# Shared-expert path and routing schedule: h2 scratch kept token-major and turned on reload, W2 low halves split on Pool, logits/count/place steps re-timed inside `work()`

A Trainium2 kernel in raw Bass, reviewed for correctness before it was run.

## The reference

~~~python
import numpy as np
import jax
import jax.numpy as jnp
def _softmax(x, axis=-1):
    return jax.nn.softmax(x, axis=axis)
def _gelu(x):
    return jax.nn.gelu(x, approximate=True)
def _silu(x):
    return jax.nn.silu(x)
def _sigmoid(x):
    return jax.nn.sigmoid(x)
def _layernorm(x, axis=-1, eps=1e-05):
    m = jnp.mean(x, axis=axis, keepdims=True)
    v = jnp.var(x, axis=axis, keepdims=True)
    return (x - m) / jnp.sqrt(v + eps)
def _scatter_add(tgt, idx, src, axis=0):
    return tgt.at[idx].add(src)
def _segment_sum(src, seg, n):
    return jax.ops.segment_sum(src, seg, n)
kernel_name = 'mk_sandwich_d1_jaxref_r4_44d4f3'
def setup_inputs(seed: int=0):
    np.random.seed(seed)
    _w = jnp.asarray
    def _L0_attn_setup():
        import jax, jax.numpy as jnp
        import numpy as np
        import math
        HIDDEN = 512
        NUM_HEADS = 16
        HEAD_DIM = HIDDEN // NUM_HEADS
        BATCH = 2
        SEQ = 1024
        BLOCK = 128
        TOPK = 64
        NEG = -1000000000.0
        def _split_heads(x):
            n, t, _ = x.shape
            return x.reshape(n, t, NUM_HEADS, HEAD_DIM).transpose(0, 2, 1, 3)
        def _local_attention(q, k, v):
            n, h, t, d = q.shape
            nb = t // BLOCK
            half = BLOCK // 2
            qb = q.reshape(n, h, nb, BLOCK, d)
            win = jnp.arange(nb)[:, None] * BLOCK - half + jnp.arange(2 * BLOCK)[None, :]
            valid = (win >= 0) & (win < t)
            winc = jnp.clip(win, 0, t - 1)
            kb = k[:, :, winc, :]
            vb = v[:, :, winc, :]
            scores = jnp.einsum('nhbqd,nhbkd->nhbqk', qb, kb) / math.sqrt(d)
            scores = jnp.where(valid[None, None, :, None, :], scores, NEG)
            probs = jax.nn.softmax(scores, axis=-1)
            ctx = jnp.einsum('nhbqk,nhbkd->nhbqd', probs, vb)
            return ctx.reshape(n, h, t, d)
        def _global_index(q):
            n, h, t, d = q.shape
            norm = jnp.linalg.norm(q, axis=-1)
            _, top_idx = jax.lax.top_k(norm, TOPK - 2)
            bos = jnp.zeros((n, h, 1), jnp.int32)
            eos = jnp.full((n, h, 1), t - 1, jnp.int32)
            return jnp.concatenate([bos, top_idx.astype(jnp.int32), eos], axis=-1)
        key = jax.random.key(seed)
        ks = jax.random.split(key, 7)
        s = 1.0 / math.sqrt(HIDDEN)
        return {'hidden_states': jax.random.normal(ks[0], (BATCH, SEQ, HIDDEN), jnp.float32), 'Wq': jax.random.normal(ks[1], (HIDDEN, HIDDEN), jnp.float32) * s, 'bq': jnp.zeros((HIDDEN,), jnp.float32), 'Wk': jax.random.normal(ks[2], (HIDDEN, HIDDEN), jnp.float32) * s, 'bk': jnp.zeros((HIDDEN,), jnp.float32), 'Wv': jax.random.normal(ks[3], (HIDDEN, HIDDEN), jnp.float32) * s, 'bv': jnp.zeros((HIDDEN,), jnp.float32)}
    _L0_attn_in = _L0_attn_setup()
    def _L0_ffn_setup():
        import jax, jax.numpy as jnp
        import numpy as np
        B, S, D = (4, 512, 512)
        E = 8
        H = 704
        CAP_F = 1.0
        def _moe(x, Wg, W1, W3, W2, sw1, sw3, sw2):
            b, sl, d = x.shape
            T = b * sl
            C = int(CAP_F * T / E)
            xt = x.reshape(T, d)
            probs = jax.nn.softmax(xt @ Wg, axis=-1)
            eidx = jnp.argmax(probs, axis=-1)
            gate = jnp.take_along_axis(probs, eidx[:, None], 1)[:, 0]
            oh = jax.nn.one_hot(eidx, E, dtype=jnp.int32)
            pos = (jnp.cumsum(oh, axis=0) * oh).sum(-1) - 1
            keep = pos < C
            flat = jnp.where(keep, eidx * C + pos, E * C)
            xd = jnp.zeros((E * C, d), x.dtype).at[flat].set(xt, mode='drop')
            xd = xd.reshape(E, C, d)
            h = jax.nn.silu(jnp.einsum('ecd,edh->ech', xd, W1)) * jnp.einsum('ecd,edh->ech', xd, W3)
            oe = jnp.einsum('ech,ehd->ecd', h, W2).reshape(E * C, d)
            out = jnp.take(oe, jnp.minimum(flat, E * C - 1), axis=0)
            out = out * (gate * keep.astype(x.dtype))[:, None]
            shared = jax.nn.silu(xt @ sw1) * (xt @ sw3) @ sw2
            return (out + shared).reshape(b, sl, d)
        key = jax.random.key(seed)
        ks = jax.random.split(key, 8)
        s = lambda fan: 1.0 / np.sqrt(fan)
        return {'x': jax.random.normal(ks[0], (B, S, D), jnp.float32), 'Wg': jax.random.normal(ks[1], (D, E), jnp.float32) * s(D), 'W1': jax.random.normal(ks[2], (E, D, H), jnp.float32) * s(D), 'W3': jax.random.normal(ks[3], (E, D, H), jnp.float32) * s(D), 'W2': jax.random.normal(ks[4], (E, H, D), jnp.float32) * s(H), 'sw1': jax.random.normal(ks[5], (D, H), jnp.float32) * s(D), 'sw3': jax.random.normal(ks[6], (D, H), jnp.float32) * s(D), 'sw2': jax.random.normal(ks[7], (H, D), jnp.float32) * s(H)}
    _L0_ffn_in = _L0_ffn_setup()
    _d = {'L0_attn_hidden_states': _L0_attn_in['hidden_states'], 'L0_attn_Wq': _L0_attn_in['Wq'], 'L0_attn_bq': _L0_attn_in['bq'], 'L0_attn_Wk': _L0_attn_in['Wk'], 'L0_attn_bk': _L0_attn_in['bk'], 'L0_attn_Wv': _L0_attn_in['Wv'], 'L0_attn_bv': _L0_attn_in['bv'], 'L0_ffn_Wg': _L0_ffn_in['Wg'], 'L0_ffn_W1': _L0_ffn_in['W1'], 'L0_ffn_W3': _L0_ffn_in['W3'], 'L0_ffn_W2': _L0_ffn_in['W2'], 'L0_ffn_sw1': _L0_ffn_in['sw1'], 'L0_ffn_sw3': _L0_ffn_in['sw3'], 'L0_ffn_sw2': _L0_ffn_in['sw2']}
    _x0 = _d['L0_attn_hidden_states']
    _d['L0_attn_hidden_states'] = jax.random.normal(jax.random.fold_in(jax.random.key(seed), 1), (2, 1024, 512), dtype=_x0.dtype)
    del _x0
    return _d
def reference(L0_attn_hidden_states, L0_attn_Wq, L0_attn_bq, L0_attn_Wk, L0_attn_bk, L0_attn_Wv, L0_attn_bv, L0_ffn_Wg, L0_ffn_W1, L0_ffn_W3, L0_ffn_W2, L0_ffn_sw1, L0_ffn_sw3, L0_ffn_sw2):
    def _L0_attn_ref(hidden_states, Wq, bq, Wk, bk, Wv, bv):
        import jax, jax.numpy as jnp
        import numpy as np
        import math
        HIDDEN = 512
        NUM_HEADS = 16
        HEAD_DIM = HIDDEN // NUM_HEADS
        BATCH = 2
        SEQ = 1024
        BLOCK = 128
        TOPK = 64
        NEG = -1000000000.0
        def _split_heads(x):
            n, t, _ = x.shape
            return x.reshape(n, t, NUM_HEADS, HEAD_DIM).transpose(0, 2, 1, 3)
        def _local_attention(q, k, v):
            n, h, t, d = q.shape
            nb = t // BLOCK
            half = BLOCK // 2
            qb = q.reshape(n, h, nb, BLOCK, d)
            win = jnp.arange(nb)[:, None] * BLOCK - half + jnp.arange(2 * BLOCK)[None, :]
            valid = (win >= 0) & (win < t)
            winc = jnp.clip(win, 0, t - 1)
            kb = k[:, :, winc, :]
            vb = v[:, :, winc, :]
            scores = jnp.einsum('nhbqd,nhbkd->nhbqk', qb, kb) / math.sqrt(d)
            scores = jnp.where(valid[None, None, :, None, :], scores, NEG)
            probs = jax.nn.softmax(scores, axis=-1)
            ctx = jnp.einsum('nhbqk,nhbkd->nhbqd', probs, vb)
            return ctx.reshape(n, h, t, d)
        def _global_index(q):
            n, h, t, d = q.shape
            norm = jnp.linalg.norm(q, axis=-1)
            _, top_idx = jax.lax.top_k(norm, TOPK - 2)
            bos = jnp.zeros((n, h, 1), jnp.int32)
            eos = jnp.full((n, h, 1), t - 1, jnp.int32)
            return jnp.concatenate([bos, top_idx.astype(jnp.int32), eos], axis=-1)
        q = _split_heads(hidden_states @ Wq + bq)
        k = _split_heads(hidden_states @ Wk + bk)
        v = _split_heads(hidden_states @ Wv + bv)
        n, h, t, d = q.shape
        ctx = _local_attention(q, k, v)
        idx = _global_index(q)
        qg = jnp.take_along_axis(q, idx[..., None], axis=-2)
        g_scores = jnp.einsum('nhqd,nhkd->nhqk', qg, k) / math.sqrt(d)
        g_probs = jax.nn.softmax(g_scores, axis=-1)
        g_ctx = jnp.einsum('nhqk,nhkd->nhqd', g_probs, v)
        bn = jnp.arange(n)[:, None, None]
        bh = jnp.arange(h)[None, :, None]
        ctx = ctx.at[bn, bh, idx].set(g_ctx)
        out = ctx.transpose(0, 2, 1, 3).reshape(n, t, h * d)
        return out
    def _L0_ffn_ref(x, Wg, W1, W3, W2, sw1, sw3, sw2):
        import jax, jax.numpy as jnp
        import numpy as np
        B, S, D = (4, 512, 512)
        E = 8
        H = 704
        CAP_F = 1.0
        def _moe(x, Wg, W1, W3, W2, sw1, sw3, sw2):
            b, sl, d = x.shape
            T = b * sl
            C = int(CAP_F * T / E)
            xt = x.reshape(T, d)
            probs = jax.nn.softmax(xt @ Wg, axis=-1)
            eidx = jnp.argmax(probs, axis=-1)
            gate = jnp.take_along_axis(probs, eidx[:, None], 1)[:, 0]
            oh = jax.nn.one_hot(eidx, E, dtype=jnp.int32)
            pos = (jnp.cumsum(oh, axis=0) * oh).sum(-1) - 1
            keep = pos < C
            flat = jnp.where(keep, eidx * C + pos, E * C)
            xd = jnp.zeros((E * C, d), x.dtype).at[flat].set(xt, mode='drop')
            xd = xd.reshape(E, C, d)
            h = jax.nn.silu(jnp.einsum('ecd,edh->ech', xd, W1)) * jnp.einsum('ecd,edh->ech', xd, W3)
            oe = jnp.einsum('ech,ehd->ecd', h, W2).reshape(E * C, d)
            out = jnp.take(oe, jnp.minimum(flat, E * C - 1), axis=0)
            out = out * (gate * keep.astype(x.dtype))[:, None]
            shared = jax.nn.silu(xt @ sw1) * (xt @ sw3) @ sw2
            return (out + shared).reshape(b, sl, d)
        return _moe(x, Wg, W1, W3, W2, sw1, sw3, sw2)
    x = L0_attn_hidden_states
    x = x + _layernorm(_L0_attn_ref(_layernorm(x, axis=-1), L0_attn_Wq, L0_attn_bq, L0_attn_Wk, L0_attn_bk, L0_attn_Wv, L0_attn_bv), axis=-1)
    x = x + _layernorm(_L0_ffn_ref(_layernorm(x, axis=-1), L0_ffn_Wg, L0_ffn_W1, L0_ffn_W3, L0_ffn_W2, L0_ffn_sw1, L0_ffn_sw3, L0_ffn_sw2), axis=-1)
    return x
_drawn_inputs = setup_inputs
def setup_inputs(seed=0):
    import zlib
    import numpy as np
    out = dict(_drawn_inputs(seed))
    spreads = {'L0_attn_bq': (0.0, 0.1), 'L0_attn_bk': (0.0, 0.1), 'L0_attn_bv': (0.0, 0.1)}
    factors = {}
    for name, (base, spread) in spreads.items():
        noise = np.random.default_rng([zlib.crc32(name.encode()), seed]).standard_normal(out[name].shape)
        drawn = base * np.exp(spread * noise) if base else spread * noise
        out[name] = jnp.asarray(drawn.astype(out[name].dtype))
    for name, factor in factors.items():
        out[name] = (out[name] * factor).astype(out[name].dtype)
    return out
~~~

## The kernel before

This version passed the check below.

Parts that the change does not touch are left out, as marked.

~~~python
from contextlib import ExitStack
import concourse.bass as bass
from concourse import mybir
ALU = mybir.AluOpType
ACT = mybir.ActivationFunctionType
AXX = mybir.AxisListType.X
F32 = mybir.dt.float32
F32R = mybir.dt.float32r
BF16 = mybir.dt.bfloat16
U32 = mybir.dt.uint32
P = 128
T = 2048
SEQ = 1024
D = 512
HEADS = 16
HD = 32
NB = 8
E = 8
H = 704
CAP = 256
TOP = 62
EPS = 1e-5
SCALE = HD ** -0.5
FAR = 4096.0
FAR_ROW = 1048576.0
VW = 2 * HD + 4
OB = 64
# ... lines 28 to 47 left out
class Queues:
    def __init__(self, sems):
        self.q = {e: [] for e in ("pe", "dve", "act", "pool", "sp")}
        self.sem = sems
        self.count = {e: 0 for e in sems}
    def do(self, e, fn, after=(), mark=True):
        inc = None
        out = None
# ... lines 56 to 60 left out
        return out
    def dma(self, e, slot, fn, after=()):
        m = slot.next()
        self.q[e].append((tuple(after), fn, (slot.sem, 16)))
# ... lines 65 to 79 left out
def sandwich(nc, x, wq, bq, wk, bk, wv, bv, wg, w1, w3, w2, s1, s3, s2, out):
    xf = x.rearrange("b t d -> (b t) d")
    outf = out.rearrange("b t d -> (b t) d")
    qd = nc.dram_tensor("scr_q", (2, D, T), F32, kind="Internal").ap()
    kd = nc.dram_tensor("scr_k", (2, D, T), F32, kind="Internal").ap()
    vd = nc.dram_tensor("scr_v", (T, HEADS // 2 * VW), F32, kind="Internal").ap()
    qtok = nc.dram_tensor("scr_qtok", (T, D), F32, kind="Internal").ap()
    ctxd = nc.dram_tensor("scr_ctx", (T, D), F32, kind="Internal").ap()
    x1d = nc.dram_tensor("scr_x1", (T, D), F32, kind="Internal").ap()
    shd = nc.dram_tensor("scr_sh", (T, D), F32, kind="Internal").ap()
    xdd = nc.dram_tensor("scr_xd", (E * CAP, D), F32, kind="Internal").ap()
    h2d = nc.dram_tensor("scr_h2", (T // 2, D), F32, kind="Internal").ap()
    oed = nc.dram_tensor("scr_oe", (E * CAP, D), F32, kind="Internal").ap()
    qrows = qtok.rearrange("t (h d) -> (t h) d", d=HD)
    crows = ctxd.rearrange("t (h d) -> (t h) d", d=HD)
    with ExitStack() as top:
        sems = {e: top.enter_context(nc.semaphore(f"s_{e}")) for e in ("pe", "dve", "act", "pool")}
        Q = Queues(sems)
        do, dma = Q.do, Q.dma
        names = iter(range(1000))
        def slot():
            return Slot(top.enter_context(nc.semaphore(f"d{next(names)}")))
        def sb(stack, name, shape, dt=F32):
            return stack.enter_context(nc.sbuf_tensor(name, shape, dt))
        banks = [top.enter_context(nc.psum_tensor(f"bank{i}", [P, 512], F32)) for i in range(4)]
        wide = top.enter_context(nc.psum_tensor("wide", [P, 1024], F32))
        wide2 = top.enter_context(nc.psum_tensor("wide2", [P, 1024], F32))
        banks += [wide2[:, 0:512], wide2[:, 512:1024]]
        def f(ap):
            return ap.bitcast(F32)
        def copy(e, dst, src, after):
            if e == "act":
                return do(e, lambda g: g.activation(dst, src, ACT.Copy), after)
            return do(e, lambda g: g.tensor_copy(dst, src), after)
        def tt(dst, a, b, op, after, e="dve"):
            return do(e, lambda g: g.tensor_tensor(dst, a, b, op), after)
        def ts(dst, a, s1_, s2_, op0, op1, after, e="dve"):
            if op1 is None:
                return do(e, lambda g: g.tensor_scalar(dst, a, s1_, None, op0), after)
            return do(e, lambda g: g.tensor_scalar(dst, a, s1_, s2_, op0, op1), after)
        def act(dst, src, fn, after, **kw):
            return do("act", lambda g: g.activation(dst, src, fn, **kw), after)
        def red(dst, src, op, after):
            return do("dve", lambda g: g.tensor_reduce(dst, src, AXX, op), after)
        def mm(ps, a, b, start, stop, after=(), mark=False):
            return do("pe", lambda g: g.matmul(ps, a, b, start=start, stop=stop, skip_group_check=True),
                      after, mark=mark)
        def tr(ps, a, idn, after=(), mark=False):
            return do("pe", lambda g: g.transpose(ps, a, idn), after, mark=mark)
        def split(hi, lo, src, e_hi, after):
            a = copy(e_hi, hi, src, after)
            b = tt(lo, src, f(hi), ALU.subtract, list(after) + [a])
# ... lines 132 to 141 left out
        FG = sb(top, "FG", [P, 16], U32)
        GK = sb(top, "GK", [P, 16])
        GC = sb(top, "GC", [P, 16, HD])
        ISC = sb(top, "ISC", [P, 2, 8], U32)
        rb = sb(top, "R13", [P, 4, 2 * H])
        r2 = sb(top, "R2", [P, 6, D])
        CXB = [sb(top, f"CX{i}", [P, D]) for i in range(3)]
        XXB = [sb(top, f"XX{i}", [P, D]) for i in range(5)]
        STC = Ring([sb(top, f"STC{i}", [P, 16]) for i in range(4)])
        WQK = [[sb(top, f"W{a}{h}", [P, 4, D], F32R) for h in "HL"] for a in "QK"]
# ... lines 152 to 156 left out
        IG = sb(early, "IG", [P, 2, 8], U32)
        G = sb(early, "G", [P, 16, HD])
        QS0 = [sb(early, f"QSe{i}", [97, SEQ], F32R) for i in range(2)]
        KS0 = [sb(early, f"KSe{i}", [97, SEQ], F32R) for i in range(2)]
        GS = [sb(early, f"GS{i}", [P, 96], F32R) for i in range(2)]
        GT = [sb(early, f"GT{i}", [96, 192], F32R) for i in range(2)]
        twice = sb(early, "twice", [P, 64])
        VS0 = [sb(early, "VSe", [P, 9, 2 * VW])]
        MX = Ring([sb(early, f"MX{i}", [P, 72]) for i in range(4)])
        MR = Ring([sb(early, f"MR{i}", [NB, P], F32R) for i in range(4)])
        W_ = Ring([wide, wide2])
# ... lines 168 to 175 left out
        NRM = [sb(early, f"NRM{b}", [16, SEQ]) for b in range(2)]
        TV = [sb(early, f"TV{b}", [16, 64]) for b in range(2)]
        TI = [sb(early, f"TI{b}", [16, 64], U32) for b in range(2)]
        IDF = [sb(early, f"IDF{b}", [16, 64]) for b in range(2)]
        FD = [sb(early, "FD", [16, 2, 64])] * 2
        FS = [sb(early, "FS", [16, 2, 64])] * 2
        EQ = [sb(early, "EQ", [16, 2, 64])] * 2
        RC = sb(early, "RC", [16, 2])
# ... lines 184 to 215 left out
        def load_bias():
# ... lines 217 to 221 left out
            dma("sp", cs, lambda g: g.dma_start(wgs[:, :, :], wg.rearrange("(k p) e -> p k e", p=P)))
        def norm_scale(src, st, after):
            a = do("dve", lambda g: g.bn_stats(st[:, 8:14], src), after)
            a = do("dve", lambda g: g.bn_aggr(st[:, 0:2], st[:, 8:14]), [a])
# ... lines 226 to 261 left out
        QS = Ring(QS0, [slot() for _ in QS0])
        KS = Ring(KS0, [slot() for _ in KS0])
        VS = Ring(VS0, [slot() for _ in VS0])
# ... lines 265 to 356 left out
        with ExitStack() as st:
# ... lines 358 to 362 left out
            WHL = WQK + [[sb(st, f"WV{h}", [P, 4, D], F32R) for h in "HL"]]
# ... lines 364 to 366 left out
            HT = Ring([sb(st, f"HT{i}", [P, 2, 4, 512], F32R) for i in range(2)])
# ... lines 368 to 403 left out
            def split_w(n, c):
# ... lines 405 to 408 left out
                m_w[n, c] = s
            def split_wv(k, e_lo):
                a = copy("act", WHL[2][0][:, k, :], wv_raw[:, k, :], [m_wv[k]])
                b = tt(WHL[2][1][:, k, :], wv_raw[:, k, :], f(WHL[2][0][:, k, :]), ALU.subtract, [a, m_wv[k]], e=e_lo)
# ... lines 413 to 621 left out
            def topk_part(b, r, part):
                N_, V_, I_ = NRM[b], TV[b], TI[b]
# ... lines 624 to 725 left out
        CX = Ring(CXB, [slot() for _ in CXB], first=fence)
        XX = Ring(XXB, [slot() for _ in XXB], first=fence)
# ... lines 728 to 739 left out
        def h_mean(t):
            if t + 2 < 16 and t + 2 != SEQ // P:
                load_tile(t + 2)
            ci, cb, mc, xi, xb, mx_ = loads[t]
            si, sb_, sf = STC.take()
            hs[t] = dict(si=si, sb=sb_, m_r=norm_scale(cb[:, :], sb_, [mc] + sf))
        def h_x1(t):
            ci, cb, mc, xi, xb, mx_ = loads[t]
            d = hs[t]
            sb_ = d["sb"]
            m_n = ts(cb[:, :], cb[:, :], sb_[:, 0:1], sb_[:, 2:3], ALU.subtract, ALU.mult, [d["m_r"]])
            m_x1 = tt(xb[:, :], xb[:, :], cb[:, :], ALU.add, [m_n, mx_], e="pool")
            CX.busy[ci].append(m_x1)
            m_s = dma("sp", x1_slots[t % 4], lambda g: g.dma_start(x1d[t * P:(t + 1) * P, :], xb[:, :]),
                      [m_x1] + ([x1_marks[t - 4]] if t >= 4 else []))
            x1_marks.append(m_s)
            XX.busy[xi].append(m_s)
            d["m_x1"] = m_x1
        def h_mean2(t):
            d = hs[t]
            d["m_r"] = norm_scale(loads[t][4][:, :], d["sb"], [d["m_x1"]])
        XT = Ring([(WQK[0][1], WQK[1][1])], first=fence_ps)
        h2free = [list(fence) for _ in range(4)]
        h2s = [slot() for _ in range(2)]
        h2_marks = []
        OWN = (2, 3, 4, 5, 8, 9, 10)
        EARLY = (0, 6, 1, 7)
        w13 = [[] for _ in range(11)]
        free13 = [[] for _ in range(11)]
        def w13_parts(c):
            h, l = (WQK[0][0], WQK[1][0]) if c in EARLY else own13
            i = (EARLY if c in EARLY else OWN).index(c)
            return h[:, :, i * P:(i + 1) * P], l[:, :, i * P:(i + 1) * P]
        def split_13(j, c, e_hi):
            g = (c if c < 6 else c - 6) // 2
            hi, lo = w13_parts(c)
            w13[c] = split(hi, lo, rb[:, :, c * P:(c + 1) * P], e_hi, [m13[j, g]] + free13[c])
            busy13[g] += w13[c]
        def h2_tile(t):
            if t % 8 == 7:
                return GC[:, :, :].rearrange("p a b -> p (a b)")
            return H2A[:, t % 8, :] if t % 8 < 4 else h2b[:, t % 8 - 4, :]
        def turned(src, dst, col, after, free, ring):
            ti, tb, tf = ring.take()
            for k in range(4):
                m_t = tr(tb[:, k * P:(k + 1) * P], src[:, k * P:(k + 1) * P], ident[:, :],
                         after + tf, mark=(k == 3))
            s = split(dst[0][:, :, col:col + P], dst[1][:, :, col:col + P],
                      tb[:, :].rearrange("p (k t) -> p k t", k=4), "act", [m_t] + free)
            ring.busy[ti] += s
            return m_t, s
        xt = {}
        def h_h2(t):
            ci, cb, mc, xi, xb, mx_ = loads[t]
            d = hs[t]
            sb_ = d["sb"]
            dst = h2_tile(t)
            m_b = do("dve", lambda g: g.scalar_tensor_tensor(
                out=sb_[:, 4:5], in0=sb_[:, 0:1], scalar=-1.0, in1=sb_[:, 2:3], op0=ALU.mult, op1=ALU.mult),
                [d["m_r"]])
            m_h = act(dst, xb[:, :], ACT.Identity, [m_b] + h2free[t % 8], bias=sb_[:, 4:5], scale=sb_[:, 2:3])
            h2free[t % 8] = []
            XX.busy[xi].append(m_h)
            STC.busy[d["si"]].append(m_h)
            d["m_h"] = m_h
        def h_turn(t):
            g4, j = divmod(t, 4)
            d = hs[t]
            if g4 < 2:
                if j == 0:
                    i, b, fr = XT.take()
                    xt[g4] = dict(i=i, b=b, x0=0, free=fr, ready=[])
                x_ = xt[g4]
                d["dst"], d["col"] = x_["b"], j * P
                m_t, d["s"] = turned(h2_tile(t), x_["b"], j * P, [d["m_h"]], x_["free"],
                                     ST_ if t < 4 else TPC)
                x_["ready"] += d["s"]
            else:
                d["li"], d["dst"], fr = XL.take()
                ti, tb, tf = TPC.take()
                for k in range(4):
                    m_t = tr(tb[:, k * P:(k + 1) * P], h2_tile(t)[:, k * P:(k + 1) * P], ident[:, :],
                             [d["m_h"]] + tf, mark=(k == 3))
                d["s"] = [copy("act", d["dst"][:, :, :], tb[:, :].rearrange("p (k t) -> p k t", k=4),
                               [m_t] + fr)]
                TPC.busy[ti] += d["s"]
                r0 = (t - 8) * P
                m = dma("sp", h2s[t % 2], lambda g: g.dma_start(
                    h2d[r0:r0 + P, :], d["dst"][:, :, :].rearrange("p k t -> p (k t)")), d["s"] + h2_marks[-2:-1])
                h2_marks.append(m)
                XL.busy[d["li"]].append(m)
            h2free[t % 8].append(m_t)
        with ExitStack() as st:
            def ring(name, n, shape, dt=F32, slots=False, first=fence_ps):
                return Ring([sb(st, f"{name}{i}", shape, dt) for i in range(n)],
                            [slot() for _ in range(n)] if slots else None, first=first)
            for r, shape, n, dt in ((QS, [97, SEQ], 6, F32R), (KS, [97, SEQ], 6, F32R), (VS, [P, 9, 2 * VW], 2, F32)):
                for i in range(len(r.bufs), n):
                    r.bufs.append(sb(st, f"late{next(names)}", shape, dt))
                    r.busy.append(list(fence))
                    r.slots.append(slot())
            CT = ring("CT", 2, [P, NB, P], slots=True, first=fence)
            PT = ring("PT", 6, [P, 512])
            PTG = ring("PTG", 3, [P, 512])
            RS = ring("RS", 2, [P, NB])
            OS = ring("OS", 2, [P, 512])
            PG = ring("PG", 1, [P, SEQ])
            SG = ring("SG", 2, [P, 4])
            ST_ = Ring(banks[0:3])
            ST_.busy = [list(marks) for marks in pj.busy[0:3]]
            O_ = Ring(banks[3:4], first=fence_ps)
            begun = fence
            m_krows = {i: m for i, m in enumerate(m_krow)}
            def late_rows():
                k0 = Q_last(Q, "pool")
                for i in range(len(m_krow), len(KS.bufs)):
                    k0 = do("pool", lambda g, b=KS.bufs[i]: g.memset(f(b[96:97, :]), -1.0), begun + [k0])
                    m_krows[i] = k0
                for b in VS.bufs[len(m_vzero):]:
# ... lines 859 to 862 left out
            UNITS = (((1, 0, 0, 256), (5, 512, 256, 512)),
# ... lines 864 to 866 left out
            def local_scores(n, u):
# ... lines 868 to 871 left out
                for t, q0, c0, c1 in UNITS[u]:
                    k0 = min(max(0, 128 * t - 64), SEQ - P)
                    m_s = mm(sbk[:, c0:c1], k[0:97, k0:k0 + P], q[0:97, q0:q0 + c1 - c0], True, True, after,
                             mark=(t, q0, c0, c1) == UNITS[u][-1])
                if u == 3:
# ... lines 877 to 882 left out
            def local_values(n, u):
                hd = heads[n]
                V = vq[n // 4]
# ... lines 886 to 958 left out
            TILES = ([0, 1, 2, 3], [4, 5, 6, 7], [8])
# ... lines 960 to 973 left out
            def global_values(i):
                g_ = gp[i]
                V = vq[i // 2]
# ... lines 977 to 1031 left out
            LAST_STEPS = {116: ((h_mean, 4),), 120: ((h_x1, 4), (h_mean, 5)),
                          124: ((h_mean2, 4), (h_x1, 5), (h_mean, 6))}
            H_AT = {0: h_mean, 5: h_x1, 7: h_mean2, 8: h_h2, 10: h_turn}
            ROW_MAX = {0: (0, 0), 3: (0, 1), 4: (1, 0), 6: (1, 1)}
            def slot_of(g):
# ... lines 1037 to 1087 left out
                for t in range(4):
                    at = g - 80 - 8 * t
                    if at in H_AT:
                        H_AT[at](t)
                for fn, t in LAST_STEPS.get(g, ()):
                    fn(t)
                if g in (117, 120, 122, 125):
                    c = EARLY[(117, 120, 122, 125).index(g)]
# ... lines 1096 to 1103 left out
            fence = [gp[15]["m_f"], Q_last(Q, "pe"), Q_last(Q, "act"), Q_last(Q, "dve"), Q_last(Q, "pool")]
            fence_ct = ctx_stored[7]
        early.close()
        with ExitStack() as st:
            XT1 = sb(st, "XT1", [P, 2, 4, 512], F32R)
            XL = Ring([sb(st, f"XL{i}", [P, 4, P]) for i in range(2)])
            h2b = sb(st, "H2B", [P, 3, D])
            CUM = sb(st, "CUM", [P, 17, E])
            W13H = sb(st, "W13H", [P, 4, 7 * P], F32R)
            W13L = sb(st, "W13L", [P, 4, 7 * P], F32R)
            W2H = sb(st, "W2H", [P, 6, D], F32R)
            W2L = sb(st, "W2L", [P, 6, D], F32R)
            HH = sb(st, "HH", [P, 2, 6, 512], F32R)
            SIL = Ring([sb(st, f"SIL{i}", [P, 512]) for i in range(2)], first=fence_ct)
            OUTR = Ring([sb(st, f"OUTR{i}", [P, D]) for i in range(2)], [slot() for _ in range(2)],
                        first=fence_ct)
            LG = sb(st, "LG", [P, 10, 4, E])
            LS = sb(st, "LS", [P, 12, 4])
            XP = sb(st, "XP", [P, 16, E])
            XS = sb(st, "XS", [P, 2, 16])
            CUMB = sb(st, "CUMB", [P, 4, E], BF16)
            OHB = sb(st, "OHB", [P, 4, E], BF16)
            FSI = sb(st, "FSI", [P, 16], U32)
            UP = Ring(banks[0:4])
            UP.busy = [list(marks) for marks in ST_.busy + O_.busy]
            DN = Ring([wide[:, 0:512], wide[:, 512:1024]], first=W_.busy[0])
            TPC = Ring([banks[4]], first=W_.busy[1])
            MSC = Ring([banks[5]], first=W_.busy[1])
            begun = fence
            own13 = (W13H, W13L)
            XT.bufs.append((XT1[:, 0, :, :], XT1[:, 1, :, :]))
            XT.busy.append(list(begun))
            h2free += [list(begun) for _ in range(3)] + [begun + sc[-2:]]
            for c in OWN:
                free13[c] = list(begun)
            free2 = [[] for _ in range(6)]
            w2m = [[] for _ in range(6)]
            def split_2(j, m, e_hi):
                w2m[m] = split(W2H[:, m, :], W2L[:, m, :], r2[:, m, :], e_hi, [m2[j, m // 2]] + free2[m] + begun + fence_ct)
                busy2[m // 2] += w2m[m]
            hfree = [[] for _ in range(6)]
            def up(XTb, x0, xready, N, step):
                ready = []
                for m in range(6):
                    pa_i, pa, f1 = UP.take()
                    if m < 5:
                        pb_i, pb, f2 = UP.take()
                        tiles = ((pa, m, f1), (pb, 6 + m, f2))
# ... lines 1152 to 1167 left out
                    m_s = act(sl[r, 0:N], a_in, ACT.Silu, [m_p] + sf)
                    m_h = tt(sl[r, 0:N], b_in, sl[r, 0:N], ALU.mult, [m_s])
                    for q in busy:
                        UP.busy[q].append(m_h)
                    lo = HH[r, 1, m, 0:N] if m < 5 else HH[0:64, 0, 5, 0:N]
                    m_hl = split(HH[r, 0, m, 0:N], lo, sl[r, 0:N], "act", [m_h] + hfree[m] + begun + fence_ct)
                    SIL.busy[si] += m_hl
                    ready.append(m_hl)
                    step(m)
                return m_p, ready
            def down(groups, hready, take, between=None):
                for tiles, ring in groups:
                    got = [ring.take() for _ in tiles]
                    for m in range(6):
                        for t, (di, ps, fr) in zip(tiles, got):
                            s = slice(t * P, (t + 1) * P)
                            after = fr + hready[m] + w2m[m]
                            if m < 5:
                                m_p = product3(ps[:, :], HH[:, 0, m, s], HH[:, 1, m, s], W2H[:, m, :], W2L[:, m, :],
                                               m == 0, False, after, mark=(t == tiles[-1]))
                            else:
                                mm(ps[:, :], HH[:, 0, 5, s], W2L[:, 5, :], False, False, after)
                                m_p = mm(ps[:, :], HH[:, 0, 5, s], W2H[:, 5, :], False, True, mark=True)
                            if m == 5:
                                take(t, ring.busy[di], ps[:, :], m_p)
                        hfree[m] = [m_p]
                        free2[m] = [m_p]
                        if between:
                            between(tiles[0], m)
            def keep(dst_of, marks):
                def take(t, busy, ps, m_p):
                    oi, ob, of = OUTR.take()
                    m_o = copy("act", ob[:, :], ps, [m_p] + of)
                    busy.append(m_o)
                    dst = dst_of(t)
                    m_st = dma("sp", OUTR.slots[oi], lambda g: g.dma_start(dst, ob[:, :]), [m_o])
                    OUTR.busy[oi].append(m_st)
                    marks.append(m_st)
                return take
            m_cum = do("dve", lambda g: g.memset(CUM[:, 0, :], 0.0), begun)
            route = dict(cum=m_cum)
            scat_slots = [slot() for _ in range(4)]
            scat = []
            def logits_group(g4):
# ... lines 1212 to 1221 left out
                route["lt"] = (li, lt, m_c)
            def logits_fold():
                li, lt, m_c = route["lt"]
                route["mi"], route["mb"], fr = MSC.take()
# ... lines 1226 to 1240 left out
            def route_count(g4):
                mb, m_l, m_cum = route["mb"], route["m_l"], route["cum"]
                lg = mb[:, 0:64].rearrange("p (j l e) -> p j l e", j=4, l=2)
                a = copy("dve", LG[:, 1, :, :], lg[:, :, 0, :], [m_l, m_cum])
                L = LG[:, 1, :, :]
                def bc(v):
                    return v.unsqueeze(2).broadcast_to([P, 4, E])
                a = red(LS[:, 0, :], L, ALU.max, [a])
                MSC.busy[route["mi"]].append(a)
                route["xp"] = tt(XP[:, 4 * g4:4 * g4 + 4, :], L, bc(LS[:, 0, :]), ALU.subtract, [a])
                b2 = tt(LG[:, 4, :, :], L, bc(LS[:, 0, :]), ALU.is_equal, [a])
                b2 = tt(LG[:, 5, :, :], LG[:, 4, :, :], wt8[:, :].unsqueeze(1).broadcast_to([P, 4, E]), ALU.mult,
                        [b2, m_cst])
                b3 = red(LS[:, 1, :], LG[:, 5, :, :], ALU.max, [b2])
                b3 = tt(LG[:, 6, :, :], LG[:, 5, :, :], bc(LS[:, 1, :]), ALU.is_equal, [b3])
                m_ohb = copy("dve", OHB[:, :, :], LG[:, 6, :, :], [b3])
                cm = m_cum
                for j in range(4):
                    t = 4 * g4 + j
                    cm = tt(CUM[:, t + 1, :], CUM[:, t, :], LG[:, 6, j, :], ALU.add, [b3, cm])
                m_cb = copy("dve", CUMB[:, :, :], CUM[:, 4 * g4:4 * g4 + 4, :], [cm])
                route.update(ohb=m_ohb, cb=m_cb, b3=b3)
            def route_place(g4):
                m_ohb, m_cb, b3 = (route[k] for k in ("ohb", "cb", "b3"))
                ui, mb, fr = UP.take()
                for j in range(4):
                    o = mb[:, 64 + j * E:64 + (j + 1) * E]
                    mm(o, trib[:, :], OHB[:, j, :], True, False, fr + [m_ohb, m_tri])
                    m_p = mm(o, onesb[:, :], CUMB[:, j, :], False, True, [m_cb, m_ones], mark=(j == 3))
                cnt = mb[:, 64:64 + 4 * E].rearrange("p (j e) -> p j e", j=4)
                a = tt(LG[:, 7, :, :], cnt, LG[:, 6, :, :], ALU.mult, [m_p])
                UP.busy[ui].append(a)
                pos = red(LS[:, 2, :], LG[:, 7, :, :], ALU.add, [a])
                a = tt(LG[:, 8, :, :], LG[:, 6, :, :], e256[:, :].unsqueeze(1).broadcast_to([P, 4, E]), ALU.mult, [b3])
                a = red(LS[:, 3, :], LG[:, 8, :, :], ALU.add, [a])
                fl = do("dve", lambda g: g.scalar_tensor_tensor(
                    out=LS[:, 4, :], in0=LS[:, 2, :], scalar=-1.0, in1=LS[:, 3, :], op0=ALU.add, op1=ALU.add), [pos, a])
                ov = ts(LS[:, 5, :], LS[:, 2, :], float(CAP) + 0.5, FAR, ALU.is_gt, ALU.mult, [pos])
                ff = tt(FSI[:, 4 * g4:4 * g4 + 4], LS[:, 4, :], LS[:, 5, :], ALU.add, [fl, ov])
                ts(FG[:, 4 * g4:4 * g4 + 4], LS[:, 4, :], float(E * CAP - 1), None, ALU.min, None, [fl])
                route["cum"] = ts(GK[:, 4 * g4:4 * g4 + 4], LS[:, 2, :], float(CAP) + 0.5, None, ALU.is_lt, None, [pos])
                for j in range(4):
                    t = 4 * g4 + j
                    scat.append(dma("pool", scat_slots[t % 4], lambda e, t=t, j=j: e.indirect_dma_start(
                        out=xdd, out_offset=bass.IndirectOffsetOnAxis(ap=FSI[:, t:t + 1], axis=0),
                        in_=h2_tile(t), in_offset=None, bounds_check=E * CAP - 1, oob_is_err=False),
                        [ff, m_zero, hs[t]["m_h"]] + ([scat[t - 4]] if t >= 4 else [])))
                    h2free[t % 8].append(scat[-1])
                if g4 == 3:
                    a = act(XP[:, :, :], XP[:, :, :], ACT.Exp, [route["xp"]])
                    a = red(XS[:, 0, :], XP[:, :, :], ALU.add, [a])
                    a = do("dve", lambda g: g.reciprocal(XS[:, 1, :], XS[:, 0, :]), [a])
                    route["cum"] = tt(GK[:, :], GK[:, :], XS[:, 1, :], ALU.mult, [a, route["cum"]])
            passes = [(0, 0), (0, 1)] + [(1 + e, e) for e in range(E)] + [(9, 2), (9, 3)]
            xin = {}
            def prepare(q, n):
                if not 2 <= q < len(passes):
                    return
                job, g = passes[q]
                rows = 2 if job < 9 else 4
                if n == 0:
                    i, b, fr = XT.take()
                    xt[q] = dict(i=i, b=b, x0=0, ready=[], free=fr, rows=[])
                d_ = xt.get(q)
                if 0 <= n - 2 < rows:
                    xi, xb, m_ = d_["rows"][n - 2]
                    c = (n - 2) * P
                    if job < 9:
                        m_t, s = turned(xb, d_["b"], c, [m_], d_["free"], TPC)
                        XX.busy[xi].append(m_t)
                    else:
                        src = xb[:, :].rearrange("p (k t) -> p k t", k=4)
                        hi, lo = (part[:, :, c:c + P] for part in d_["b"])
                        m_hi = copy("act", hi, src, [m_] + d_["free"])
                        s = [m_hi, tt(lo, src, f(hi), ALU.subtract, [m_hi, m_] + d_["free"], e="pool")]
                        XX.busy[xi] += s
                    d_["ready"] += s
                if n < rows:
                    xi, xb, xf_ = XX.take()
                    r0 = g * CAP + n * P if job < 9 else (g - 2) * 512 + n * P
                    src = xdd if job < 9 else h2d
                    m_ = dma("sp", XX.slots[xi], lambda e: e.dma_start(xb[:, :], src[r0:r0 + P, :]),
                             xf_ + (scat[-4:] if job < 9 else h2_marks[-2:]))
                    d_["rows"].append((xi, xb, m_))
            m_sh, m_oe, finals = [], [], []
            ga_slots = [slot() for _ in range(8)]
            gfree = [[] for _ in range(8)]
            comb = {}
            def fetch(t, shared):
                i = len(comb) % 8
                gb = h2_tile(i)
                fr, h2free[i] = h2free[i], []
                mg = dma("pool", ga_slots[i], lambda e: e.indirect_dma_start(
                    out=gb, out_offset=None, in_=oed,
# ... lines 1335 to 1338 left out
                if shared:
                    ci, cb, cf = CX.take()
                    cb, busy = cb[:, :], CX.busy[ci]
                    mc = [dma("sp", CX.slots[ci], lambda g: g.dma_start(cb, shd[t * P:(t + 1) * P, :]), cf + m_sh)]
                xi, xb, xf_ = XX.take()
                mx_ = dma("sp", XX.slots[xi], lambda g: g.dma_start(xb[:, :], x1d[t * P:(t + 1) * P, :]),
                          xf_ + x1_marks[-4:])
                comb[t] = (gb, gfree[i], mg, cb, busy, mc, xi, xb, mx_)
            def combine(t, other, after, release):
                gb, gbusy, mg, cb, busy, mc, xi, xb, mx_ = comb[t]
                src = cb if other is None else other
                a = do("dve", lambda g: g.scalar_tensor_tensor(
                    out=cb, in0=gb, scalar=GK[:, t:t + 1], in1=src, op0=ALU.mult, op1=ALU.add),
                    [mg] + mc + after)
                gbusy.append(a)
# ... lines 1354 to 1356 left out
            def conclude(t):
                gb, gbusy, mg, cb, busy, mc, xi, xb, mx_, si, sb_, m_r = comb[t]
                m_n = ts(cb, cb, sb_[:, 0:1], sb_[:, 2:3], ALU.subtract, ALU.mult, [m_r])
                STC.busy[si].append(m_n)
                m_f = tt(xb[:, :], xb[:, :], cb, ALU.add, [m_n, mx_])
                busy.append(m_f)
                m_o = dma("sp", XX.slots[xi], lambda g: g.dma_start(outf[t * P:(t + 1) * P, :], xb[:, :]), [m_f])
                XX.busy[xi].append(m_o)
                finals.append(m_o)
            tick = [7]
            PLACE_AT = {9: 0, 18: 2}
            def work():
                n = tick[0]
                tick[0] += 1
                if n == 7:
                    logits_group(0)
                if n == 8:
                    logits_fold()
                if n == 12:
                    logits_group(1)
                for back, fn in ((5, h_logits), (4, h_turn), (3, h_h2), (2, h_mean2), (1, h_x1), (0, h_mean)):
                    t = n - back
                    if (8 if fn is h_logits else 4) <= t < 16:
                        fn(t)
                    if fn is h_turn and n in (8, 16, 20):
                        route_count((n - 8) // 4)
                if n in PLACE_AT:
                    route_place(PLACE_AT[n])
            work()
            reload, reload2 = {}, {}
            for q, (job, g) in enumerate(passes):
                if job < 8 and passes[q + 1][0] != job:
                    for g3, at in enumerate(((q, 4), (q + 1, 0), (q + 1, 1))):
                        reload.setdefault(at, []).append((job + 2, g3))
                if job < 9 and (q == 0 or passes[q - 1][0] != job):
                    for g3, at in enumerate(((q, 2), (q, 4), (q + 1, 0))):
                        reload2.setdefault(at, []).append((job + 1, g3))
            for q, (job, g) in enumerate(passes):
                d_ = xt[q]
                N = 256 if 1 <= job <= 8 else 512
                first = q == 0 or passes[q - 1][0] != job
                last = q == len(passes) - 1 or passes[q + 1][0] != job
                last = last and job < 9
                def next_13(m):
                    split_13(job + 1, m, "act")
                    if m < 5:
                        split_13(job + 1, 6 + m, "act")
                def step(m):
                    if q >= 2 and job < 9:
                        prepare(q + 1, m)
                    for j, g3 in reload.pop((q, m), []):
                        load_13(j, g3)
                    for j, g3 in reload2.pop((q, m), []):
                        load_2(j, g3)
                    if last and m % 2 == 1:
                        next_13(m // 2)
                    if first:
                        split_2(job, m, "act")
                    if q == 0 and m < 4:
                        split_13(0, m + 2, "act")
                        if m < 3:
                            split_13(0, m + 8, "act")
                        else:
                            for g3 in range(3):
                                load_13(1, g3)
                    if q == 0 and m == 5:
                        logits_fold()
                        route_count(1)
                    if m < 5 and q < 2:
                        work()
                    if q == 1 and m == 5:
                        route_place(3)
                    if job == 9:
                        t0 = 4 * (g - 2)
                        if m < 4:
                            fetch(t0 + m, True)
                        if 0 <= m - 2 < 4:
                            conclude(t0 + m - 2)
                        if 0 <= m - 1 < 4:
                            combine(t0 + m - 1, None, [], lambda a: None)
                        if m >= 4:
                            fetch(4 * g + 2 * m - 8, False)
                            fetch(4 * g + 2 * m - 7, False)
                        prepare(q + 1, m)
                mark_up, hr = up(d_["b"], d_["x0"], d_["ready"], N, step)
                XT.busy[d_["i"]].append(mark_up)
                if last:
                    for m in range(3, 6):
                        next_13(m)
                pairs = [((0, 1), DN), ((2, 3), DN)]
                if job == 0:
                    k_ = keep(lambda t: shd[(4 * g + t) * P:(4 * g + t + 1) * P, :], m_sh)
                    if q == 1:
                        TPC.bufs.append(banks[5])
                        TPC.busy.append(list(MSC.busy[0]))
                    def take(t, busy, ps, m_p):
                        k_(t, busy, ps, m_p)
                        if q == 1 and t == 1:
                            prepare(2, 0)
                            prepare(2, 1)
                    def between(t0, m):
                        if q == 0 and (t0, m) in ((0, 1), (0, 4), (2, 1), (2, 4)):
                            work()
                        if q == 0 and (t0, m) == (0, 3):
                            route_place(1)
                        if q == 1 and (t0, m) == (2, 4):
                            prepare(2, 2)
                            prepare(2, 3)
                    down(pairs, hr, take, between)
                elif job < 9:
                    down(pairs[0:1], hr, keep(lambda t: oed[g * CAP + t * P:g * CAP + (t + 1) * P, :], m_oe))
                else:
                    def take(t, busy, ps, m_p):
                        combine(4 * g + t, ps, [m_p], lambda a: busy.append(a))
# ... lines 1471 to 1474 left out
                    down(pairs[0:1] + [((2,), UP), ((3,), UP)], hr, take)
        every = finals + stores + qkstore + qtstore + vstore + x1_marks + scat + m_sh + m_oe + h2_marks \
            + sc + [m for ms in ctx_stored.values() for m in ms]
        Q.q["sp"].append((tuple(every), lambda g: None, None))
# ... lines 1479 to 1496 left out
_INS = ['L0_attn_hidden_states', 'L0_attn_Wq', 'L0_attn_bq', 'L0_attn_Wk', 'L0_attn_bk', 'L0_attn_Wv', 'L0_attn_bv',
        'L0_ffn_Wg', 'L0_ffn_W1', 'L0_ffn_W3', 'L0_ffn_W2', 'L0_ffn_sw1', 'L0_ffn_sw3', 'L0_ffn_sw2']
_OUTS = [((2, 1024, 512), 'float32')]
def kernel(**inputs):
# ... lines 1501 to 1506 left out
    for name in _INS:
        a = _np.ascontiguousarray(inputs[name])
        arrays[f"in_{name}_dram"] = a
        args.append(nc.dram_tensor(f"in_{name}_dram", a.shape, _mybir.dt.from_np(a.dtype), kind="ExternalInput").ap())
    for i, (shape, dtype) in enumerate(_OUTS):
        dt = _mybir.dt.from_np(_np.dtype(dtype))
        args.append(nc.dram_tensor(f"out_{i}_dram", shape, dt, kind="ExternalOutput").ap())
# ... lines 1514 to 1518 left out
~~~

## The change

The second half of the normalised tokens is now stored to `h2d` as soon as `h_h2` makes it, token-major, and the last two shared passes turn it on TensorE with the same `turned` helper that the expert passes use. The subtraction for the low half of W2 goes to Pool for job 0, which takes load off VectorE. Folding, counting and placing of router group 1 move into the `work()` pipeline through `if n in (8, 13):`, `COUNT_AT` and `PLACE_AT`, so that job 0 needs fewer special cases. In job 9, `prepare` runs ahead of the fetch and combine steps.

~~~diff
--- before.py
+++ after.py
@@ -801,8 +801,14 @@
             h2free[t % 8] = []
             XX.busy[xi].append(m_h)
             STC.busy[d["si"]].append(m_h)
             d["m_h"] = m_h
+            if t >= 8:
+                r0 = (t - 8) * P
+                m = dma("sp", h2s[t % 2], lambda g: g.dma_start(h2d[r0:r0 + P, :], dst),
+                        [m_h] + h2_marks[-2:-1])
+                h2_marks.append(m)
+                h2free[t % 8].append(m)
         def h_turn(t):
             g4, j = divmod(t, 4)
             d = hs[t]
             if g4 < 2:
@@ -822,13 +828,8 @@
                              [d["m_h"]] + tf, mark=(k == 3))
                 d["s"] = [copy("act", d["dst"][:, :, :], tb[:, :].rearrange("p (k t) -> p k t", k=4),
                                [m_t] + fr)]
                 TPC.busy[ti] += d["s"]
-                r0 = (t - 8) * P
-                m = dma("sp", h2s[t % 2], lambda g: g.dma_start(
-                    h2d[r0:r0 + P, :], d["dst"][:, :, :].rearrange("p k t -> p (k t)")), d["s"] + h2_marks[-2:-1])
-                h2_marks.append(m)
-                XL.busy[d["li"]].append(m)
             h2free[t % 8].append(m_t)
         with ExitStack() as st:
             def ring(name, n, shape, dt=F32, slots=False, first=fence_ps):
                 return Ring([sb(st, f"{name}{i}", shape, dt) for i in range(n)],
@@ -1137,10 +1138,12 @@
             for c in OWN:
                 free13[c] = list(begun)
             free2 = [[] for _ in range(6)]
             w2m = [[] for _ in range(6)]
-            def split_2(j, m, e_hi):
-                w2m[m] = split(W2H[:, m, :], W2L[:, m, :], r2[:, m, :], e_hi, [m2[j, m // 2]] + free2[m] + begun + fence_ct)
+            def split_2(j, m, e_lo):
+                after = [m2[j, m // 2]] + free2[m] + begun + fence_ct
+                a = copy("act", W2H[:, m, :], r2[:, m, :], after)
+                w2m[m] = [a, tt(W2L[:, m, :], r2[:, m, :], f(W2H[:, m, :]), ALU.subtract, after + [a], e=e_lo)]
                 busy2[m // 2] += w2m[m]
             hfree = [[] for _ in range(6)]
             def up(XTb, x0, xready, N, step):
                 ready = []
@@ -1303,18 +1306,10 @@
                     xt[q] = dict(i=i, b=b, x0=0, ready=[], free=fr, rows=[])
                 d_ = xt.get(q)
                 if 0 <= n - 2 < rows:
                     xi, xb, m_ = d_["rows"][n - 2]
-                    c = (n - 2) * P
-                    if job < 9:
-                        m_t, s = turned(xb, d_["b"], c, [m_], d_["free"], TPC)
-                        XX.busy[xi].append(m_t)
-                    else:
-                        src = xb[:, :].rearrange("p (k t) -> p k t", k=4)
-                        hi, lo = (part[:, :, c:c + P] for part in d_["b"])
-                        m_hi = copy("act", hi, src, [m_] + d_["free"])
-                        s = [m_hi, tt(lo, src, f(hi), ALU.subtract, [m_hi, m_] + d_["free"], e="pool")]
-                        XX.busy[xi] += s
+                    m_t, s = turned(xb, d_["b"], (n - 2) * P, [m_], d_["free"], TPC)
+                    XX.busy[xi].append(m_t)
                     d_["ready"] += s
                 if n < rows:
                     xi, xb, xf_ = XX.take()
                     r0 = g * CAP + n * P if job < 9 else (g - 2) * 512 + n * P
@@ -1363,24 +1358,24 @@
                 m_o = dma("sp", XX.slots[xi], lambda g: g.dma_start(outf[t * P:(t + 1) * P, :], xb[:, :]), [m_f])
                 XX.busy[xi].append(m_o)
                 finals.append(m_o)
             tick = [7]
-            PLACE_AT = {9: 0, 18: 2}
+            COUNT_AT, PLACE_AT = {8: 0, 13: 1, 16: 2, 20: 3}, {9: 0, 14: 1, 18: 2}
             def work():
                 n = tick[0]
                 tick[0] += 1
                 if n == 7:
                     logits_group(0)
-                if n == 8:
+                if n in (8, 13):
                     logits_fold()
                 if n == 12:
                     logits_group(1)
                 for back, fn in ((5, h_logits), (4, h_turn), (3, h_h2), (2, h_mean2), (1, h_x1), (0, h_mean)):
                     t = n - back
                     if (8 if fn is h_logits else 4) <= t < 16:
                         fn(t)
-                    if fn is h_turn and n in (8, 16, 20):
-                        route_count((n - 8) // 4)
+                    if fn is h_turn and n in COUNT_AT:
+                        route_count(COUNT_AT[n])
                 if n in PLACE_AT:
                     route_place(PLACE_AT[n])
             work()
             reload, reload2 = {}, {}
@@ -1401,44 +1396,40 @@
                     split_13(job + 1, m, "act")
                     if m < 5:
                         split_13(job + 1, 6 + m, "act")
                 def step(m):
-                    if q >= 2 and job < 9:
+                    if q >= 2:
                         prepare(q + 1, m)
                     for j, g3 in reload.pop((q, m), []):
                         load_13(j, g3)
                     for j, g3 in reload2.pop((q, m), []):
                         load_2(j, g3)
                     if last and m % 2 == 1:
                         next_13(m // 2)
                     if first:
-                        split_2(job, m, "act")
+                        split_2(job, m, "pool" if job == 0 else "dve")
                     if q == 0 and m < 4:
                         split_13(0, m + 2, "act")
                         if m < 3:
                             split_13(0, m + 8, "act")
                         else:
                             for g3 in range(3):
                                 load_13(1, g3)
-                    if q == 0 and m == 5:
-                        logits_fold()
-                        route_count(1)
-                    if m < 5 and q < 2:
+                    if m < 5 and q < 2 or q == 0:
                         work()
                     if q == 1 and m == 5:
                         route_place(3)
                     if job == 9:
                         t0 = 4 * (g - 2)
-                        if m < 4:
-                            fetch(t0 + m, True)
                         if 0 <= m - 2 < 4:
                             conclude(t0 + m - 2)
                         if 0 <= m - 1 < 4:
                             combine(t0 + m - 1, None, [], lambda a: None)
-                        if m >= 4:
+                        if m < 4:
+                            fetch(t0 + m, True)
+                        else:
                             fetch(4 * g + 2 * m - 8, False)
                             fetch(4 * g + 2 * m - 7, False)
-                        prepare(q + 1, m)
                 mark_up, hr = up(d_["b"], d_["x0"], d_["ready"], N, step)
                 XT.busy[d_["i"]].append(mark_up)
                 if last:
                     for m in range(3, 6):
@@ -1454,12 +1445,10 @@
                         if q == 1 and t == 1:
                             prepare(2, 0)
                             prepare(2, 1)
                     def between(t0, m):
-                        if q == 0 and (t0, m) in ((0, 1), (0, 4), (2, 1), (2, 4)):
+                        if q == 0 and (t0, m) in ((0, 2), (2, 0), (2, 4)):
                             work()
-                        if q == 0 and (t0, m) == (0, 3):
-                            route_place(1)
                         if q == 1 and (t0, m) == (2, 4):
                             prepare(2, 2)
                             prepare(2, 3)
                     down(pairs, hr, take, between)
~~~

## The check

The check is the build for the chip, then a run in the instruction-level simulator with its race detector on. The run must end, and the outputs must be finite and agree with the reference within bounds. The ways it can end:

A. it passes
B. a data race: two accesses to the same memory (SBUF, PSUM or DRAM) that nothing orders, a PSUM bank conflict among them
C. a semaphore race: a wait that different increments can meet, or an increment or clear that is not ordered with a wait and can change what the wait sees
D. deadlock or hang: instructions wait on each other for ever, whether the build finds the cycle, the simulator stops, or the run times out
E. NaN or inf turns up in an output or on the way
F. wrong values: finite, but they differ from the reference by more than the check allows
G. a read of memory that was never written or still holds another tile's data, or an access out of bounds
H. the build refuses the kernel: no space, an operand or instruction that the hardware rules do not allow, or a check of the builder such as low-precision accumulation
I. the chip stops the program with an error

## The review, before the run

**Tick schedule.** `work()` runs once before the loop (n=7). The new condition `m < 5 and q < 2 or q == 0` gives n=8..13 in the six steps of pass 0. The three `between` points give 14, 15 and 16, and pass 1 gives 17..21. Every `h_*` stage is still reached, and `h_logits(15)` falls at n=20.

**MSC bank (`banks[5]`), the place that deserves the least trust.** `MSC` is a ring of one bank. `logits_fold` takes it and PE writes into columns 0:64. `route_count` reads all four 16-column slots (`lg[:, :, 0, :]`) and only then appends its release to `MSC.busy`.

In the old code `logits_fold(); route_count(1)` ran back to back at m==5, after n=12. `h_logits(8)` followed at n=13 and found that release in the ring.

Now n=13 runs `logits_fold()` first and then the stage loop. The loop starts with `(5, h_logits)`, and t = 13-5 = 8 passes `8 <= t < 16`. `route_count(1)` is called only after `h_turn(9)`. So `h_logits(8)` comes between the fold and the count of group 1.

The body of `h_logits` is not shown. No fold is called for groups 2 and 3, yet `route_count` reads `route["mb"]` and releases `MSC.busy[route["mi"]]`. Hence `h_logits` must write this same bank, almost certainly with a take at j==0.

That take finds an empty busy list, because count 1 has not been emitted. Two things follow:
- Tile 8's logits land on tile 4's slot before count 1 reads it.
- At n=14 `h_logits(9)` writes slot 1 with no wait on count 1's VectorE copy, since its group's take came before that release.

No other chain orders this write after the copy. Between them PE runs `down` m=0..2, which waits on `hready`, `w2m` and DN marks, all made before count 1. The ACT copy in `h_turn(9)` is also emitted before count 1. A PE write and a VectorE read of the same PSUM columns are therefore unordered. If `m_l` is set only at j==3, `h_logits(8)` itself races with the copy. The Trainium skill's PSUM page calls for guarding such pairs by bank and quadrant. Without a race report, tile 4's tokens would be routed by tile 8's logits, which gives wrong values.

At n=8 the same pattern is harmless: t=3 fails the bound, so no `h_logits` comes between. Counts 2 and 3 follow `h_logits(11)` and `h_logits(15)` as before.

**Places and h2 tiles.** Place 0 at n=9 precedes `h_h2(8)` at n=11. Place 1 at the end of n=14 precedes `h_h2(12)` at n=15. The scatter marks are in `h2free` in time.

**h2d store.** It waits `[m_h]` and the mark two back on the same slot. `h2free[t % 8].append(m)` protects the tile until the gather. `r0` and `dst` are bound per call. Reloads wait `h2_marks[-2:]`, the last mark of each slot.

**Layout.** `h2d` is now token-major, and `turned` gives the same `[P, 4, 128]` halves as the expert path. The four columns of 128 fit the 512-wide XT buffer. `xb` is read only by the transposes, so releasing it on `m_t` is enough.

**XL.** The store no longer holds it. The next ACT overwrite waits on transposes that PE runs after `h_logits`. Safe.

**XX, five buffers, job 9.** Walking m=0..5 with `prepare` first, each take finds its previous release already appended. For example, the m=2 fetch reuses row 0's buffer just after `turned`. Safe.

**split_2.** Operands are in SBUF only. Pool's subtract waits `after + [a]`, and both marks enter `w2m` and `busy2`. Pool already produced an F32R low half in the old `prepare`. Safe.

**Deadlock.** In the code shown, every wait names a mark already created when it is emitted, and the queues keep that order. No cycle found.

Chances: A 8, B 63, C 2, D 3, E 1, F 19, G 2, H 2, I 0.

Forecast: B

## The result

The version failed with a data race.

~~~text
PsumBankConflict: PSUM bank conflict (core 0): PE WRITE(wide2) and the earlier DVE READ(wide2) both use PSUM bank 7, partitions 0-31, and nothing orders them: the earlier instruction is DVE instruction #654 and engine PE is only synchronized with DVE instructions through #652. Two engines may not access one 2048-byte PSUM bank within the same 32-partition quadrant at the same time, reads included and whether or not their bytes overlap (here partitions 0-127 on DVE and 0-127 on PE): the bank is one single-ported RAM per partition and the hardware does not arbitrate. On trn2 the NEFF runs to completion and NRT reports TRAINIUM_NC_ERROR_TYPE_PSUM_COLLISION (NRT_EXEC_COMPLETED_WITH_ERR, code 1004), a colliding read can return corrupted data and a colliding Activation or DVE write is mostly dropped; measured for every pairing of a PE write, an Activation read or write and a DVE read or write in one block, clean across quadrants and across banks. Order the two with a semaphore wait, or put them on different banks. (neuron-cc's scheduler fences such pairs, in a pass concourse does not run; Tile serializes the accesses to each PSUM bank.)
Prior Instruction I-4714 : DVE TensorCopy wait:S[s_pe]>=668 out=[dt.float32@LG_set+32:[[320, 128], [1, 32]]] in=[dt.float32@wide2_set+512:[[1024, 128], [16, 4], [1, 8]]]  update:S[s_dve]++1
Current Instruction I-8882 :  PE Matmult wait:S[s_act]>=473 out=[dt.float32@wide2_set+528:[[1024, 128], [1, 8]]] in=[dt.float32@wgs_set:[[32, 128], [1, 8]], dt.float32@XL1_set:[[512, 128], [1, 128]]] start_tensor_calc=True stop_tensor_calc=False tile_size=(128, 128) tile_position=(0, 0) 
~~~

## The repair

A later version passed the same check. Against the failing version:

~~~diff
--- before.py
+++ after.py
@@ -1363,23 +1363,23 @@
             def work():
                 n = tick[0]
                 tick[0] += 1
                 if n == 7:
                     logits_group(0)
                 if n in (8, 13):
                     logits_fold()
                 if n == 12:
                     logits_group(1)
-                for back, fn in ((5, h_logits), (4, h_turn), (3, h_h2), (2, h_mean2), (1, h_x1), (0, h_mean)):
+                for back, fn in ((4, h_turn), (5, h_logits), (3, h_h2), (2, h_mean2), (1, h_x1), (0, h_mean)):
                     t = n - back
                     if (8 if fn is h_logits else 4) <= t < 16:
                         fn(t)
-                    if fn is h_turn and n in COUNT_AT:
+                    if n in COUNT_AT and fn is (h_turn if n < 16 else h_logits):
                         route_count(COUNT_AT[n])
                 if n in PLACE_AT:
                     route_place(PLACE_AT[n])
             work()
             reload, reload2 = {}, {}
             for q, (job, g) in enumerate(passes):
                 if job < 8 and passes[q + 1][0] != job:
                     for g3, at in enumerate(((q, 4), (q + 1, 0), (q + 1, 1))):
                         reload.setdefault(at, []).append((job + 2, g3))
~~~

## Which parts matter

Each of these was run through the same check:

- only the part of the repair at lines 1372 to 1372 (from `for back, fn in ((5, h_logits), (4, h_turn), (3, h_h2), (2, h_mean2), `) of the failing version: failed with a data race, as before
- only the part of the repair at lines 1376 to 1376 (from `if fn is h_turn and n in COUNT_AT:`) of the failing version: failed with a data race, as before

## Why

The fault is an emission order inside `work()` around the single bank of `MSC` (`banks[5]`, the second half of `wide2`). The change moved the fold and count of group 1 to tick 13, through `if n in (8, 13):` and `COUNT_AT = {8: 0, 13: 1, ...}`. The stage list stayed as it was: `((5, h_logits), (4, h_turn), ...)`, with the count emitted only after `h_turn`.

Ticks: `work()` before the loop is n=7, and the six steps of pass 0 are n=8 to 13. At n=13 the order is `logits_fold()`, `h_logits(8)`, `h_turn(9)`, `route_count(1)`. `h_logits(8)` is the first tile of the next group. It comes before the release `MSC.busy[route["mi"]].append(a)` that `route_count(1)` makes, so the bank's next user finds no mark of that count. The next call is n=14, in `between` at (0, 2), and `h_logits(9)` writes there.

The message fits number for number:
- The earlier access is a DVE TensorCopy to `LG_set+32`, which is `LG[:, 1, :, :]`. It reads `wide2_set+512` as `[16, 4], [1, 8]`, which is `lg[:, :, 0, :]`. That is the first copy of `route_count`.
- The PE matmul writes 8 columns at `wide2_set+528`. Since 528 - 512 = 16, this is slot j=1.
- The matmul reads `XL1_set`. `h_turn` hands the two `XL` buffers out in turn from tile 8, so tile 9 holds XL1 and has j=1. Tile 13 also holds XL1, but `h_logits(12)`, the first tile of its group, follows count 2's release.
- The copy is DVE #654 and PE is ordered only through #652. The matmul waits on `s_act`, and the ACT copy in `h_turn(9)` was emitted before the copy it would have to follow.

The two accesses touch the same columns, not just the same bank.

In the version before, `logits_fold()` and `route_count(1)` ran back to back at step m == 5. `h_logits(8)` came later, so its release was in place.

The repair needs both edited lines. Putting `(4, h_turn)` before `(5, h_logits)` gives, at n=13, fold, `h_turn(9)`, count 1, `h_logits(8)`. The release is now listed before the next group touches the bank. The condition `fn is (h_turn if n < 16 else h_logits)` then keeps counts 2 and 3 after `h_logits(11)` and `h_logits(15)`, the last tiles they must read.

The runs of parts agree: each line alone still fails with a data race.
- With only the condition changed, n=13 is unchanged.
- With only the order changed, count 2 at n=16 precedes `h_logits(11)`, and count 3 at n=20 precedes `h_logits(15)`. Their reports are not printed, so that these are the pairs caught is a reading of the code.

The pair is a cure: the count reads its group before the next group's writes are issued, and those writes follow its release. The h2d layout, `split_2` on Pool, `prepare` and the job 9 order are untouched by the repair.

Not settled: the bodies of `h_logits` and `Ring` are not printed. It is therefore open where exactly the bank is taken and which PE mark the copy's `s_pe>=668` is. It is also open whether tile 8's logits always replaced tile 4's before the copy.

## On a chip

It can do harm on a chip: the Trainium skill's PSUM page records that a TensorE write and a VectorE read in one bank and quadrant at the same time raise `PSUM_COLLISION`, end with status 1004 and return wrong data. Even without an overlap in time the code leaves the order open, so group 1 can be routed by logits of the next group's tiles. No run on a chip is shown.

## The review in hindsight

The review was right in letter and place. The deciding step was to write out the order within tick 13: "So `h_logits(8)` comes between the fold and the count of group 1." From that it named the pair the tool later printed: `h_logits(9)` on slot 1 against count 1's VectorE copy. It also closed the other way out by noting that the ACT copy in `h_turn(9)` is emitted before count 1.

One sentence was firmer than its basis when written: "Without a race report, tile 4's tokens would be routed by tile 8's logits". That holds if the mark the copy waits for comes from `h_logits(8)`. The review itself allowed the other case two sentences earlier, where the copy waits only for the fold and may read in time. The report leans towards the first case without settling it: it names the write of `h_logits(9)` and not that of `h_logits(8)`, which in the second case would be just as unordered with the copy.

## What to carry to other kernels

When a step that reads a one-buffer ring and releases it is moved to another tick, write out the emission order within that tick and look for the buffer's next user. A release appended after the next user's take does not order that user. Check every trip: here ticks 8, 16 and 20 were sound and only tick 13 had a next-group write between fold and count. A reorder that cures one trip can break another, as the failed run of the first repair line alone suggests.
